# A change to a kernel

A Trainium2 kernel in raw Bass. Each change is traced through the code before it is run; then its result is given, and at the end why.

## The inputs

From the reference program:

~~~python
kernel_name = 'mk_gnn_preln_d1_gnn_r8_42dbf4'
_drawn_inputs = setup_inputs
def setup_inputs(seed: int=0):
    np.random.seed(seed)
    _w = jnp.asarray
    def _rec_inputs():
        import jax
        import jax.numpy as jnp
        _gk = jax.random.key(seed)
        x = -0.0003713 + 1 * jax.random.normal(jax.random.fold_in(_gk, 1), (12500, 128), jnp.float32)
        src = jax.random.randint(jax.random.fold_in(_gk, 2), (200000,), 0, 12500, jnp.int32)
        dst = jax.random.randint(jax.random.fold_in(_gk, 3), (200000,), 0, 12500, jnp.int32)
        _o = jnp.argsort(dst, stable=True)
        src = src[_o]
        dst = dst[_o]
        edge_weight = jax.random.uniform(jax.random.fold_in(_gk, 12), (200000,), jnp.float32, 0.0, 0.999999)
        return (x, src, dst, edge_weight)
    x, src, dst, edge_weight = _rec_inputs()
    def _L0_gnn_setup():
        import jax
        import jax.numpy as jnp
        import numpy as np
        N = 12500
        D = 128
        M = 200000
        TOPK = 16
        DECAY_LAMBDA = 1.0
        key = jax.random.key(seed)
        ks = jax.random.split(key, 7)
        scale = 1.0 / np.sqrt(D)
        return {'node_feats': jax.random.normal(ks[0], (N, D), jnp.float32), 'edge_index': jax.random.randint(ks[1], (2, M), 0, N, dtype=jnp.int64), 'edge_dt': jax.random.uniform(ks[2], (M,), jnp.float32), 'W_self': jax.random.normal(ks[3], (D, D), jnp.float32) * scale, 'W_msg': jax.random.normal(ks[4], (D, D), jnp.float32) * scale, 'W_Q': jax.random.normal(ks[5], (D, D), jnp.float32) * scale, 'W_K': jax.random.normal(ks[6], (D, D), jnp.float32) * scale}
    _L0_gnn_all = _L0_gnn_setup()
    _L0_gnn_in = {k: v for k, v in _L0_gnn_all.items() if k in ('W_self', 'W_msg', 'W_Q', 'W_K')}
    del _L0_gnn_all
    return {'x': x, 'src': src, 'dst': dst, 'edge_weight': edge_weight, 'L0_gnn_W_self': _L0_gnn_in['W_self'], 'L0_gnn_W_msg': _L0_gnn_in['W_msg'], 'L0_gnn_W_Q': _L0_gnn_in['W_Q'], 'L0_gnn_W_K': _L0_gnn_in['W_K']}
def setup_inputs(seed=0):
    import zlib
    import numpy as np
    out = dict(_drawn_inputs(seed))
    spreads = {}
    factors = {}
    for name, (base, spread) in spreads.items():
        noise = np.random.default_rng([zlib.crc32(name.encode()), seed]).standard_normal(out[name].shape)
        drawn = base * np.exp(spread * noise) if base else spread * noise
        out[name] = jnp.asarray(drawn.astype(out[name].dtype))
    for name, factor in factors.items():
        out[name] = (out[name] * factor).astype(out[name].dtype)
    return out
~~~

## The kernel

This version passes the check below. Parts that the changes do not touch are left out, as marked.

~~~python
import concourse.bass as bass
from concourse import mybir
from contextlib import ExitStack
class Line:
    def __init__(self, sem, names):
        self.sem, self.names = sem, names
        self.done = 0
    def mark(self, ins, b, name):
        at = b * len(self.names) + self.names.index(name)
        assert at == self.done, (b, name, self.done)
        self.done += 1
        ins.then_inc(self.sem, 1)
    def at(self, b, name):
        return b * len(self.names) + self.names.index(name) + 1
    def wait(self, eng, b, name):
        if b >= 0:
            eng.wait_ge(self.sem, self.at(b, name))
def gnn_kernel(nc, x, src, dst, ew, w_self, w_msg, w_q, w_k, out):
    f32, i32, bf16, i16 = mybir.dt.float32, mybir.dt.int32, mybir.dt.bfloat16, mybir.dt.int16
    ALU, ACT, AX = mybir.AluOpType, mybir.ActivationFunctionType, mybir.AxisListType
    N, D, M = 12500, 128, 200000
    NB, B = 125, 100
    T, TP, SLOT = 18, 18, 48
    DW = 3 * SLOT + 2
    CAP = T * 128
    RUN = 1600
    NR = M // RUN
    MP = M + CAP
    ROWS = 98
    SCALE = 1.0 / D ** 0.5
    NEG = -3.0e38
    TAKEN = -3.4e38
    LEAST = -2.0e38
    TINY = 1.0e-30
    EPS = 1e-5
    GG = [4, 4, 4, 2, 4]
    GQ = [4, 4, 4, 4, 2]
    OC = [0, 6, 12, 18]
    RED = [8, 10]
    GP = [5, 5, 4, 4]
    SURE = 16
    AHEAD = 4
    CH = [16, 16, 16, 14, 14, 12, 10]
    NCH = len(CH)
    C0 = [sum(CH[:c]) for c in range(NCH + 1)]
    RBC = 3
    CP = [4, 4, 4, 4, 4, 4, 3]
    H = nc.dram_tensor("H_table", [N, D], f32, kind="Internal").ap()
    D16 = nc.dram_tensor("D16_table", [1, MP], i16, kind="Internal").ap()
    META = nc.dram_tensor("META_table", [4, MP], f32, kind="Internal").ap()
    ctx = ExitStack()
    with ctx:
        def sb(name, shape, dt=f32):
            return ctx.enter_context(nc.sbuf_tensor(name, shape, dt))
        def pb(name):
            return ctx.enter_context(nc.psum_tensor(name, [128, 512], f32))
        def sem(name):
            return ctx.enter_context(nc.semaphore(name))
        iota = sb("iota", [128, 128])
        pidx = sb("pidx", [128, 1])
        ident = sb("ident", [128, 128])
        boff = sb("boff", [128, B])
        boffp = sb("boffp", [128, B])
        identb = sb("identb", [128, 128], bf16)
        thr = sb("thr", [128, 1])
        ones = sb("ones", [128, 1])
        wts = sb("wts", [128, 4, 128])
        A = sb("A", [128, 128])
        WsT = sb("WsT", [128, 128])
        WmT = sb("WmT", [128, 128])
        zc = sb("zc", [128, 1])
        epsc = sb("epsc", [128, 1])
        X = sb("X", [128, ROWS, 128])
        st6 = sb("st6", [128, ROWS, 6])
        mean = sb("mean", [128, ROWS])
        dif = sb("dif", [128, ROWS])
        var = sb("var", [128, ROWS])
        rstd = sb("rstd", [128, ROWS])
        nmr = sb("nmr", [128, ROWS])
        rawt = sb("rawi", [128, RUN + 1], i32)
        rawi = rawt[0:NR, :]
        rawd = sb("rawd", [NR, RUN + 1])
        ewtt = sb("ewt", [128, RUN])
        ewt = ewtt[0:NR, :]
        stt = sb("stt", [NR, RUN])
        carry = sb("carry", [NR, 1])
        cmask = sb("cmask", [NR, NR])
        ctmp = sb("ctmp", [NR, NR])
        pad = sb("pad", [4, CAP])
        pad16 = sb("pad16", [1, CAP], i16)
        dst16 = sb("dst16", [NR, RUN], i16)
        cnt1 = sb("cnt1", [128, 1])
        win = sb("win", [128, 1])
        wini = sb("wini", [128, 1], i32)
        cnt2 = sb("cnt2", [128, 1])
        rb = sb("rb", [128, 1])
        rbrow = sb("rbrow", [1, 128], i32)
        rbf = sb("rbf", [1, 128])
        alrow = sb("alrow", [1, 128], i32)
        alf = sb("alf", [1, 128])
        cprow = sb("cprow", [1, 128], i32)
        MR = [sb(f"MR{q}", [128, 128]) for q in range(2)]
        dec_ = [sb(f"dec{q}", [128, TP]) for q in range(3)]
        idx = [sb(f"idx{q}", [128, TP], i32) for q in range(3)]
        dB = [a[:, 0:T * 64].bitcast(i16) for a in (rawt, ewtt)]
        hb = [sb(f"hb{q}", [128, 128]) for q in range(2)]
        xb = [sb(f"xb{q}", [128, 128]) for q in range(2)]
        hT = [sb(f"hT{q}", [128, 128]) for q in range(5)]
        G3 = [sb(f"G3{q}", [128, 3, 128], bf16) for q in range(2)]
        Gr = sb("Gr", [128, 128])
        Et = [sb(f"E{q}", [128, T * 128]) for q in range(2)] + [
            X[:, a:a + T, :].rearrange("p t d -> p (t d)") for a in (26, 26 + T)]
        P = X[:, 26 + 2 * T:26 + 3 * T, :].rearrange("p t d -> p (t d)")
        junk = X[:, 26 + 3 * T:26 + 4 * T, :].rearrange("p t d -> p (t d)")
        OT = [sb(f"OT{q}", [128, T, 128], bf16) for q in range(3)]
        O = [sb(f"O{q}", [128, T * 128], bf16) for q in range(3)]
        D01 = [sb(f"D01{q}", [128, T, SLOT], bf16) for q in range(3)]
        Dm = sb("Dm", [128, T, DW], bf16)
        DmW = Dm[:, :, :].rearrange("p t c -> p (t c)").bitcast(f32).rearrange("p (t c) -> p t c", t=T)
        srct = sb("srct", [NR, RUN])
        dect = sb("dect", [NR, RUN])
        eid, neq, dec = Et[0][0:NR, 0:RUN], Et[1][0:NR, 0:RUN], dect[:, :]
        srcf = srct[:, :]
        srci = srcf.bitcast(i32)
        wrunt = sb("wrun", [128, RUN], i32)
        wjunkt = sb("wjunk", [128, RUN], bf16)
        wrun, wjunk = wrunt[:, :], wjunkt[:, :]
        s = sb("s", [128, TP])
        sd = [sb(f"sd{q}", [128, TP]) for q in range(2)]
        s2 = sb("s2", [128, TP, 2], bf16)
        s2w = s2[:, :, :].rearrange("p t k -> p (t k)").bitcast(f32)
        sr = sb("sr", [128, TP])
        w = sb("w", [128, TP])
        dx = sb("dx", [128, TP])
        ed = sb("ed", [128, TP])
        ge = sb("ge", [128, TP])
        gr = sb("gr", [128, TP])
        DEG = sb("DEG", [128, B])
        CNT = sb("CNT", [128, B])
        pen = sb("pen", [128, SLOT])
        Sm = sb("Sm", [128, SLOT])
        S2 = sb("S2", [128, SLOT])
        over = sb("over", [128, SLOT])
        v8 = sb("v8", [128, 16])
        neg = sb("neg", [128, 1])
        ex = sb("ex", [128, SLOT])
        wk = sb("wk", [128, SLOT])
        den = sb("den", [128, 1])
        rden = sb("rden", [128, 1])
        V = sb("V", [128, 3])
        Vr = sb("Vr", [128, 3])
        V3 = sb("V3", [128, 3, 3], bf16)
        we = sb("we", [128, TP, 3])
        Us = sb("Us", [128, 128])
        ob = [sb(f"ob{q}", [128, 128]) for q in range(2)]
        def weighted(b):
            return P if b < B - 1 else junk
        hot = X[:, 16, 0:B]
        hrow = X[0:1, 17:21, :].rearrange("p a b -> p (a b)")
        hgap, hnone, hlost = (X[0:1, k, :] for k in (21, 22, 23))
        hint = sb("hint", [1, B + 1], i32)
        bcol = sb("bcol", [128, 1])
        FM = sb("FM", [128, 4])
        fidx = sb("fidx", [128, 1], i32)
        fdl = sb("fdl", [128, 1])
        fs = sb("fs", [128, 2])
        tie = sb("tie", [128, 4])
        FE, FOT, FO, GF, DG, FW, FP, UA, EQ, KP, CU = (X[:, k, :] for k in range(11))
        C1, C2 = X[:, 12:14, :].rearrange("p a b -> p (a b)"), X[:, 14:16, :].rearrange("p a b -> p (a b)")
        FC = 16 + 128
        pAW = pb("pAW")
        pA, pW = pAW[:, 0:128], pAW[:, 128:128 + 9 * T].rearrange("p (t i v) -> p t i v", i=3, v=3)
        pBC = pb("pBC")
        pB, pC = pBC[:, 0:128], pBC[:, 128:256]
        pG = [pb(f"pG{g}") for g in range(3)]
        pS = pb("pS")
        pHM, pL = pS[:, 160:160 + TP], pS[:, 192:192 + TP]
        pU = pb("pU")
        pO = pU[:, 128:256]
        pT = pb("pT")
        def gx(g):
            return pG[g][:, :] if g < 3 else pS[:, 256:512] if g == 3 else pT[:, :]
        s_x = [sem(f"s_x{c}") for c in range(NCH)]
        s_w = sem("s_w")
        s_dst = sem("s_dst")
        s_src = sem("s_src")
        s_ew = sem("s_ew")
        s_io = sem("s_io")
        s_v = sem("s_v")
        s_a = sem("s_a")
        s_p = sem("s_p")
        s_run = sem("s_run")
        s_ht = sem("s_ht")
        s_mt = sem("s_mt")
        s_mr = [sem(f"s_mr{q}") for q in range(2)]
        s_db = [sem(f"s_db{q}") for q in range(2)]
        s_hb = [sem(f"s_hb{q}") for q in range(2)]
        s_xb = [sem(f"s_xb{q}") for q in range(2)]
        s_st = [sem(f"s_st{q}") for q in range(2)]
        s_g = sem("s_g")
        s_er = sem("s_er")
        s_gp = [sem(f"s_gp{k}") for k in range(AHEAD)]
        s_relay = sem("s_relay")
        s_fl = sem("s_fl")
        s_fg = sem("s_fg")
        s_tick = sem("s_tick")
        SEL = ["deg", "pen", "Shm", "Sl", "Sm", "m8a", "top", "mr1", "m8b", "thr", "cnt", "rec", "Vh", "Vr", "Vm", "Vl"]
        VM = Line(sem("VM"), [f"s{g}" for g in range(5)] + ["r0", "r1", "sd", "sh", "sr", "sm", "sl", "sw", "D"])
        VW = Line(sem("VW"), SEL + ["we", "dx", "ge", "gr", "w"])
        VF = Line(sem("VF"), ["fin"])
        VA = Line(sem("VA"), ["idx", "dec", "D01"])
        VB = Line(sem("VB"), ["Gr", "Gl"])
        VO = Line(sem("VO"), ["O0", "O1", "O2"])
        PG = Line(sem("PG"), ["Gx0", "Gx1", "Gx2", "Gx3"])
        PX = Line(sem("PX"), ["Gx4"])
        PT = Line(sem("PT"), [f"T{g}" for g in range(5)])
        PM = Line(sem("PM"), ["agg0", "agg1", "agg2", "agg3", "out"])
        PS_ = Line(sem("PSc"), ["Sc"])
        PW = Line(sem("PW"), ["Wx"])
        PA = Line(sem("PA"), ["mT"])
        PB = Line(sem("PB"), ["hT", "G"])
        LP = Line(sem("LP"), ["P2", "P3"])
        AC = Line(sem("AC"), ["cp"])
        AX_ = Line(sem("AX"), ["den"])
        AE = Line(sem("AE"), ["ed"])
        AT = Line(sem("AT"), [f"T{g}" for g in range(5)])
        AU = Line(sem("AU"), ["U"])
        AM = Line(sem("AM"), ["P0", "P1", "P2", "P3"])
        AB = Line(sem("AB"), ["hT", "Gh", "Gm"])
        g0 = [sum(GG[:g]) for g in range(5)]
        q0 = [sum(GQ[:g]) for g in range(5)]
        p0 = [sum(GP[:g]) for g in range(4)]
        def landed(eng, b, t):
            if b >= 0:
                k = t % AHEAD
                eng.wait_ge(s_gp[k], 16 * ((3 if k < 2 else 4) * b + t // AHEAD + (0 if k == 1 else 1)))
        class Once:
            def __init__(self, sm, names):
                self.sem, self.names, self.done = sm, names, 0
            def mark(self, ins, name):
                assert self.names[self.done] == name, (name, self.names[self.done])
                self.done += 1
                ins.then_inc(self.sem, 1)
            def wait(self, eng, name):
                eng.wait_ge(self.sem, self.names.index(name) + 1)
        vn = ["zero", "ident", "identb", "mr0", "rawd", "neq", "val", "scan", "c1", "winr", "win", "wini",
              "ctmp", "carry", "stt"]
        for c in range(NCH + 1):
            if c < NCH:
                vn += [f"{k}{c}" for k in ("bn", "sum", "dif", "mean", "sq", "m2", "var")]
            if c > 0:
                vn += [f"rstd{c - 1}", f"nmr{c - 1}"]
            if c == RBC:
                vn += ["cnt2", "rb"]
            if c == RBC + 1:
                vn += ["rbrow", "rbf", "al", "alf", "step", "cp"]
        vn += ["zero2"]
        VS = Once(s_v, vn)
        AS = Once(s_a, ["dec", "d16", "srcf", "A", "WsT", "WmT"] + ["sq0"] + [f"{k}{c - 1 + (k == 'sq')}" for c in range(1, NCH) for k in ("sq", "h")] + [f"h{NCH - 1}"])
        PS = Once(s_p, ["smp", "A", "WsT", "WmT", "last", "rb"])
        IO = Once(s_io, ["iota", "pidx", "boff", "boffp", "thr", "eid", "cmask", "pad", "pad16", "slot"] +
                  [f"{k}{c}" for c in range(NCH) for k in ("n", "h")])
        xr = x[0:127 * ROWS, :].rearrange("(p r) d -> p r d", r=ROWS)
        hr = H[0:127 * ROWS, :].rearrange("(p r) d -> p r d", r=ROWS)
        tail = N - ROWS
        first = 127 * ROWS - tail
        nht = sum(2 + (max(C0[c], first) < C0[c + 1]) for c in range(NCH))
        dst2 = dst.rearrange("(p r) -> p r", r=RUN)
        src2 = src.rearrange("(p r) -> p r", r=RUN)
        ew2 = ew.rearrange("(p r) -> p r", r=RUN)
        PARTS = [(0, 112), (112, 127)]
        R_ = slice(0, NB)
        def step(engine, fn, dmas=0):
            return ("step", engine, fn, dmas)
        def repeat(kind, steps):
            return (kind, None, steps, 0)
        def fetch(e, v):
            for k in (0, 1, 3):
                last = e.dma_start(FM[:, k:k + 1], META[k, bass.ds(v["e0"], 128)].rearrange("(p a) -> p a", a=1),
                                   allow_slow_non_contiguous=True).then_inc(s_fl, 16)
            return last
        SCORES = [
            step("SP", fetch, 3),
            step("DVE", lambda e, v: (e.tensor_copy(fidx[:, :], FM[:, 0:1]),
                                      e.tensor_tensor(fdl[:, :], FM[:, 1:2], bcol[:, :], ALU.subtract))[-1]),
            step("Pool", lambda e, v: e.indirect_dma_start(
                out=FE, out_offset=None, in_=H,
                in_offset=bass.IndirectOffsetOnAxis(ap=fidx[:, 0:1], axis=0)).then_inc(s_fg, 16), 1),
            step("DVE", lambda e, v: e.tensor_scalar(FOT, iota[:, :], fdl[:, 0:1], None, ALU.is_equal)),
            step("PE", lambda e, v: e.transpose(pA[R_, 0:128], FOT[:, R_], ident[:, :])),
            step("ACT", lambda e, v: e.activation(FO[R_, :], pA[R_, 0:128], ACT.Copy)),
            step("PE", lambda e, v: e.matmul(pB[:, 0:128], lhsT=FO[R_, :], rhs=GF[R_, :], start=True, stop=True)),
            step("DVE", lambda e, v: e.tensor_tensor_reduce(out=DG, in0=FE, in1=pB[:, 0:128], scale=1.0, scalar=0.0,
                                                            op0=ALU.mult, op1=ALU.add, accum_out=fs[:, 0:1])),
            step("DVE", lambda e, v: e.tensor_tensor(fs[:, 1:2], fs[:, 0:1], FM[:, 3:4], ALU.mult)),
            step("DVE", lambda e, v: e.tensor_scalar(DG, ident[:, :], fs[:, 1:2], None, ALU.mult)),
            step("PE", lambda e, v: e.matmul(pS[R_, 0:128], lhsT=FOT[:, R_], rhs=DG, start=True, stop=True)),
            step("DVE", lambda e, v: e.tensor_scalar(EQ[R_, :], FO[R_, :], 1.0, -NEG, ALU.subtract, ALU.mult)),
            step("DVE", lambda e, v: e.tensor_tensor(C1[R_, 16:FC], pS[R_, 0:128], EQ[R_, :], ALU.add)),
        ]
        BEST = [
            step("DVE", lambda e, v: e.max(v8[R_, 0:8], C1[R_, 0:FC])),
            step("DVE", lambda e, v: e.match_replace(C2[R_, 0:FC], v8[R_, 0:8], C1[R_, 0:FC], TAKEN)),
            step("DVE", lambda e, v: e.max(v8[R_, 8:16], C2[R_, 0:FC])),
            step("DVE", lambda e, v: e.tensor_copy(C1[R_, 0:16], v8[R_, 0:16])),
        ]
        MIX = [
            step("DVE", lambda e, v: (e.scalar_tensor_tensor(EQ[R_, :], C1[R_, 16:FC], v8[R_, 15:16], FO[R_, :], ALU.is_equal, ALU.mult),
                                      e.tensor_scalar(KP[R_, :], C1[R_, 16:FC], v8[R_, 15:16], None, ALU.is_gt))[-1]),
            step("DVE", lambda e, v: e.tensor_tensor_scan(CU[R_, :], EQ[R_, :], EQ[R_, :], tie[R_, 0:1], ALU.add, ALU.max)),
            step("DVE", lambda e, v: e.tensor_copy(tie[R_, 0:1], CU[R_, 127:128])),
            step("DVE", lambda e, v: e.scalar_tensor_tensor(EQ[R_, :], CU[R_, :], tie[R_, 1:2], EQ[R_, :], ALU.is_le, ALU.mult)),
            step("DVE", lambda e, v: e.tensor_tensor(KP[R_, :], KP[R_, :], EQ[R_, :], ALU.add)),
            step("ACT", lambda e, v: e.activation(FW[R_, :], C1[R_, 16:FC], ACT.Exp, bias=neg[R_, :])),
            step("DVE", lambda e, v: e.scalar_tensor_tensor(FW[R_, :], FW[R_, :], rden[R_, 0:1], KP[R_, :], ALU.mult, ALU.mult)),
            step("PE", lambda e, v: e.transpose(pB[:, R_], FW[R_, :], ident[R_, R_])),
            step("ACT", lambda e, v: e.activation(FP[:, R_], pB[:, R_], ACT.Copy)),
            step("PE", lambda e, v: e.matmul(pU[:, R_], lhsT=FE, rhs=FP[:, R_], start=True, stop=True)),
            step("DVE", lambda e, v: e.tensor_tensor(UA[:, R_], UA[:, R_], pU[:, R_], ALU.add)),
        ]
        HEAVY = [
            step("SP", lambda e, v: (e.dma_start(hb[0][R_, :], H[bass.ds(v["b"] * NB, NB), :]).then_inc(s_fl, 16),
                                     e.dma_start(xb[0][R_, :], x[bass.ds(v["b"] * NB, NB), :]).then_inc(s_fl, 16)), 2),
            step("DVE", lambda e, v: (e.memset(UA, 0.0), e.memset(C1[:, 0:16], NEG), e.memset(tie[:, 0:1], 0.0),
                                      e.tensor_copy(bcol[:, :], boff[:, bass.ds(v["b"], 1)]))[-1]),
            step("PE", lambda e, v: e.transpose(pB[:, R_], hb[0][R_, :], ident[R_, R_])),
            step("ACT", lambda e, v: e.activation(hT[0][:, R_], pB[:, R_], ACT.Copy)),
            step("PE", lambda e, v: e.matmul(pA[R_, 0:128], lhsT=hT[0][:, R_], rhs=A[:, :], start=True, stop=True)),
            step("ACT", lambda e, v: e.activation(GF[R_, :], pA[R_, 0:128], ACT.Copy)),
            repeat("edges", SCORES + BEST),
            step("DVE", lambda e, v: e.tensor_scalar(neg[R_, :], v8[R_, 0:1], -1.0, None, ALU.mult)),
            step("ACT", lambda e, v: e.activation(ex[R_, 0:16], v8[R_, 0:16], ACT.Exp, bias=neg[R_, :])),
            step("DVE", lambda e, v: e.tensor_scalar(wk[R_, 0:16], v8[R_, 0:16], v8[R_, 15:16], None, ALU.is_equal)),
            step("DVE", lambda e, v: e.tensor_reduce(tie[R_, 1:2], wk[R_, 0:16], AX.X, ALU.add)),
            step("DVE", lambda e, v: e.tensor_reduce(den[R_, :], ex[R_, 0:16], AX.X, ALU.add)),
            step("DVE", lambda e, v: e.reciprocal(rden[R_, :], den[R_, :])),
            repeat("edges", SCORES + MIX),
            step("PE", lambda e, v: (e.matmul(pO[R_, :], lhsT=hT[0][:, R_], rhs=WsT[:, :], start=True, stop=False),
                                     e.matmul(pO[R_, :], lhsT=UA[:, R_], rhs=WmT[:, :], start=False, stop=True))[-1]),
            step("DVE", lambda e, v: e.scalar_tensor_tensor(ob[0][R_, :], pO[R_, :], 0.0, xb[0][R_, :], ALU.max, ALU.add)),
            step("SP", lambda e, v: e.dma_start(out[bass.ds(v["b"] * NB, NB), :], ob[0][R_, :]).then_inc(s_fl, 16), 1),
        ]
        FLAGS = [
            step("DVE", lambda e, v: e.tensor_scalar(hot[R_, :], CNT[R_, :], float(SURE), None, ALU.is_gt)),
            step("DVE", lambda e, v: e.scalar_tensor_tensor(hot[R_, :], DEG[R_, :], float(SLOT), hot[R_, :], ALU.is_gt, ALU.max)),
            step("PE", lambda e, v: e.matmul(pS[0:1, 0:B], lhsT=ones[R_, :], rhs=hot[R_, :], start=True, stop=True)),
            step("DVE", lambda e, v: (e.tensor_scalar(hrow[:, 0:B], pS[0:1, 0:B], 0.0, None, ALU.is_gt),
                                      e.tensor_tensor(hrow[:, B:2 * B], rbf[0:1, 1:B + 1], alf[0:1, 0:B], ALU.subtract),
                                      e.tensor_tensor(hrow[:, 2 * B:3 * B], alf[0:1, 1:B + 1], alf[0:1, 0:B], ALU.subtract))[-1]),
            step("DVE", lambda e, v: (e.tensor_scalar(hgap[:, 1:B + 1], hrow[:, 2 * B:3 * B], float((T - 1) * 128), None, ALU.is_gt),
                                      e.tensor_scalar(hnone[:, 1:B + 1], hrow[:, 2 * B:3 * B], 0.0, None, ALU.is_equal),
# ... lines 352 to 360 left out
        CLOSE = [step("SP", None)]
        def relay(eng, me):
# ... lines 363 to 366 left out
            def held(sm, value):
                eng.wait_ge(sm, value)
                eng.sem_inc(s_tick, 1)
            def walk(steps):
                behind = 0
                for kind, engine, what, dmas in steps:
# ... lines 373 to 379 left out
                    if engine == me:
# ... lines 381 to 389 left out
                        if dmas > 0:
                            eng.reg_add(mine, mine, 16 * dmas)
                            held(s_fl if me == "SP" else s_fg, mine)
                            eng.sem_inc(s_relay, 1)
                        else:
                            ins.then_inc(s_relay, 1)
                    behind += 1
                if behind:
                    eng.reg_add(place, place, behind)
            def general():
                walk(CLOSE)
                held(s_relay, place)
                some = eng.value_load(hint[0:1, B:B + 1], min_val=0, max_val=B)
                with eng.If(some > 0):
                    with eng.Fori(0, B) as b:
                        v["b"] = b
                        this = eng.value_load(hint[0:1, bass.ds(b, 1)], min_val=0, max_val=1)
                        with eng.If(this > 0):
                            v["r0"] = eng.value_load(rbrow[0:1, bass.ds(b, 1)], min_val=0, max_val=M)
                            v["r1"] = eng.value_load(rbrow[0:1, bass.ds(b + 1, 1)], min_val=0, max_val=M)
                            walk(HEAVY)
# ... lines 411 to 426 left out
            def put(row, tile):
                eng.dma_start(META[row, 0:M].rearrange("(p r) -> p r", r=RUN), tile).then_inc(s_mt, 16)
# ... lines 429 to 439 left out
            IO.wait(eng, "slot")
            put(2, stt[:, :])
            def meta(b):
                q = b % 2
                PA.wait(eng, b - 2, "mT")
                r = eng.value_load(alrow[0:1, b:b + 1], min_val=0, max_val=M)
                for k in range(4):
                    eng.dma_start(MR[q][32 * k:32 * k + T, :],
                                  META[k, bass.ds(r, CAP)].rearrange("(t e) -> t e", e=128)).then_inc(s_mr[q], 16)
            def spread(b):
                q = b % 2
                VO.wait(eng, b - 2, "O2")
                r = eng.value_load(alrow[0:1, b:b + 1], min_val=0, max_val=M)
                eng.dma_start(dB[q][:, :], D16[0:1, bass.ds(r, CAP)].to_broadcast([128, CAP])).then_inc(s_db[q], 16)
            def load_h(b):
                q = b % 2
                PB.wait(eng, b - 2, "hT")
                eng.dma_start(hb[q][0:NB, :], H[b * NB:(b + 1) * NB, :]).then_inc(s_hb[q], 16)
            def load_x(b):
                q = b % 2
                VF.wait(eng, b - 2, "fin")
                eng.dma_start(xb[q][0:NB, :], x[b * NB:(b + 1) * NB, :]).then_inc(s_xb[q], 16)
            def store(b):
                VF.wait(eng, b, "fin")
                eng.dma_start(out[b * NB:(b + 1) * NB, :], ob[b % 2][0:NB, :]).then_inc(s_st[b % 2], 16)
            for c in range(NCH):
                a, z = C0[c], C0[c + 1]
                AS.wait(eng, f"h{c}")
                IO.wait(eng, f"h{c}")
                for p, q in PARTS:
                    eng.dma_start(hr[p:q, a:z, :], X[p:q, a:z, :]).then_inc(s_ht, 16)
                lo = max(a, first)
                if lo < z:
                    eng.dma_start(H[tail + lo:tail + z, :].rearrange("(p r) d -> p r d", p=1), X[127:128, lo:z, :]).then_inc(s_ht, 16)
                if c == NCH - 4:
                    VS.wait(eng, "mr0")
                    VS.wait(eng, "cp")
                    eng.wait_ge(s_mt, 16 * 7)
                    meta(0)
                if c == NCH - 3:
                    meta(1)
            AS.wait(eng, "dec")
            spread(0)
            spread(1)
            meta(2)
            meta(3)
            eng.wait_ge(s_ht, 16 * nht)
            load_h(0)
            load_h(1)
            load_h(2)
            spread(2)
            for j in range(B):
                if j + 4 < B:
                    meta(j + 4)
                if j + 3 < B:
                    load_h(j + 3)
                if j + 3 < B:
                    spread(j + 3)
                load_x(j)
                if j >= 2:
                    store(j - 2)
            store(B - 2)
            store(B - 1)
            eng.wait_ge(s_st[0], 16 * (B // 2))
            eng.wait_ge(s_st[1], 16 * (B // 2))
            walk, general = relay(eng, "SP")
            walk(FLAGS)
            general()
        @block.gpsimd
        def _(eng):
            small = dict(allow_small_or_imprecise_dtypes=True)
            IO.mark(eng.iota(iota[:, :], pattern=[[1, 128]], base=0, channel_multiplier=0, **small), "iota")
            IO.mark(eng.iota(pidx[:, :], pattern=[[0, 1]], base=0, channel_multiplier=1, **small), "pidx")
            IO.mark(eng.iota(boff[:, :], pattern=[[NB, B]], base=0, channel_multiplier=0, **small), "boff")
            IO.mark(eng.iota(boffp[:, :], pattern=[[NB, B]], base=0, channel_multiplier=1, **small), "boffp")
            IO.mark(eng.iota(thr[:, :], pattern=[[0, 1]], base=0, channel_multiplier=NB, **small), "thr")
            IO.mark(eng.iota(eid, pattern=[[1, RUN]], base=0, channel_multiplier=RUN, **small), "eid")
            IO.mark(eng.iota(cmask[:, :], pattern=[[-1, NR]], base=0, channel_multiplier=1, **small), "cmask")
            VS.wait(eng, "wini")
            eng.indirect_dma_start(out=wrun, out_offset=None, in_=dst2,
                                   in_offset=bass.IndirectOffsetOnAxis(ap=wini[:, 0:1], axis=0)).then_inc(s_run, 16)
            IO.mark(eng.iota(pad[:, :], pattern=[[0, CAP]], base=0, channel_multiplier=-1, **small), "pad")
            IO.mark(eng.iota(pad16[:, :], pattern=[[0, CAP]], base=-1, channel_multiplier=0, **small), "pad16")
            VS.wait(eng, "stt")
            IO.mark(eng.tensor_tensor(stt[:, :], eid, stt[:, :], ALU.subtract), "slot")
            for c in range(NCH):
                VS.wait(eng, f"nmr{c}")
                for r in range(C0[c], C0[c] + CP[c]):
                    last = eng.tensor_scalar(X[:, r, :], X[:, r, :], rstd[:, r:r + 1], nmr[:, r:r + 1], ALU.mult, ALU.add)
                IO.mark(last, f"n{c}")
                IO.wait(eng, f"n{c}")
                rows = X[:, C0[c]:C0[c] + CP[c], :]
                IO.mark(eng.tensor_scalar(rows, rows, 0.0, None, ALU.max), f"h{c}")
            VS.wait(eng, "cp")
            VS.wait(eng, "zero")
            eng.wait_ge(s_ht, 16 * nht)
            def gather(b, t, signal):
                q = b % 4
                return eng.indirect_dma_start(
                    out=Et[q][:, t * 128:(t + 1) * 128], out_offset=None, in_=H,
                    in_offset=bass.IndirectOffsetOnAxis(ap=idx[b % 3][:, t:t + 1], axis=0)).then_inc(signal, 16)
            total = eng.alloc_register("total")
            eng.reg_mov(total, 0)
            def edges_of(b):
                r0 = eng.value_load(alrow[0:1, b:b + 1], min_val=0, max_val=M)
                r1 = eng.value_load(alrow[0:1, b + 1:b + 2], min_val=0, max_val=M)
                return eng.snap(r1 - r0, min_val=0, max_val=M)
            n = edges_of(0)
            for b in range(B):
                VA.wait(eng, b, "idx")
                PM.wait(eng, b - 4, "agg3")
                if b == 2:
                    VS.wait(eng, "zero2")
                AC.wait(eng, b - 4, "cp")
                for t in range(SURE, T):
                    landed(eng, b - 1, t - AHEAD)
                    with eng.If(n > (t - 1) * 128):
                        gather(b, t, s_g)
                        eng.reg_add(total, total, 16)
                eng.reg_add(total, total, 16)
                for t in range(1 if b else 0, SURE):
                    if t < AHEAD:
                        landed(eng, b - 1, SURE - AHEAD + t)
                    elif t == AHEAD and b > 0:
                        landed(eng, b - 1, SURE - AHEAD)
                    elif t == AHEAD + 1:
                        eng.wait_ge(s_g, total)
                        eng.sem_inc(s_er, 1)
                    else:
                        landed(eng, b, t - AHEAD)
                    gather(b, t, s_g if t == 1 else s_gp[t % AHEAD])
                if b + 1 < B:
                    n = edges_of(b + 1)
            walk, general = relay(eng, "Pool")
            walk(FLAGS)
            general()
        @block.vector
        def _(eng):
            for q in range(2):
                eng.memset(Et[q][:, 16 * 128:], 0.0)
            eng.memset(zc[:, :], 0.0)
            eng.memset(epsc[:, :], EPS)
            eng.memset(ones[:, :], 1.0)
            eng.memset(s[:, :], 0.0)
            eng.memset(Dm[:, :, 3 * SLOT:], 1.0)
            VS.mark(eng.memset(rawi[0:1, 0:1], -1), "zero")
            IO.wait(eng, "pidx")
            VS.mark(eng.tensor_scalar(ident[:, :], iota[:, :], pidx[:, 0:1], None, ALU.is_equal), "ident")
            VS.mark(eng.tensor_scalar(identb[:, :], iota[:, :], pidx[:, 0:1], None, ALU.is_equal), "identb")
            eng.memset(MR[0][:, :], 0.0)
            VS.mark(eng.memset(MR[1][:, :], 0.0), "mr0")
            eng.wait_ge(s_dst, 32)
            VS.wait(eng, "zero")
            VS.mark(eng.tensor_copy(rawd[:, :], rawi[:, :]), "rawd")
            VS.wait(eng, "rawd")
            VS.mark(eng.tensor_tensor(neq, rawd[:, 1:], rawd[:, 0:RUN], ALU.not_equal), "neq")
            VS.wait(eng, "neq")
            IO.wait(eng, "cmask")
            VS.mark(eng.tensor_tensor(neq, neq, eid, ALU.mult), "val")
            VS.wait(eng, "val")
            VS.mark(eng.tensor_tensor_scan(stt[:, :], neq, neq, 0.0, ALU.max, ALU.max), "scan")
            PS.wait(eng, "smp")
            VS.mark(eng.tensor_scalar(wjunk[:, 0:NR], pG[0][:, 0:NR], thr[:, 0:1], 0.0, ALU.is_lt, ALU.add,
                                      accum_out=cnt1[:, :]), "c1")
            VS.wait(eng, "c1")
            VS.mark(eng.tensor_scalar(win[:, :], cnt1[:, :], -1.0, 0.0, ALU.add, ALU.max), "winr")
            VS.wait(eng, "winr")
            VS.mark(eng.tensor_scalar(rb[:, :], win[:, :], float(RUN), None, ALU.mult), "win")
            VS.mark(eng.tensor_copy(wini[:, :], win[:, :]), "wini")
            PS.wait(eng, "last")
            VS.mark(eng.scalar_tensor_tensor(ctmp[:, :], cmask[:, :], 0.0, pG[1][0:NR, 0:NR], ALU.is_gt, ALU.mult), "ctmp")
            VS.wait(eng, "ctmp")
            VS.mark(eng.tensor_reduce(carry[:, :], ctmp[:, :], AX.X, ALU.max), "carry")
            VS.wait(eng, "carry")
            VS.mark(eng.tensor_scalar(stt[:, :], stt[:, :], carry[:, 0:1], None, ALU.max), "stt")
            def stats(c):
                a, z = C0[c], C0[c + 1]
                eng.wait_ge(s_x[c], 48)
                for r in range(a, z):
                    last = eng.bn_stats(st6[:, r, :], X[:, r, :])
                VS.mark(last, f"bn{c}")
                VS.wait(eng, f"bn{c}")
                me, mo = st6[:, a:z, 1], st6[:, a:z, 4]
                VS.mark(eng.tensor_tensor(mean[:, a:z], me, mo, ALU.add), f"sum{c}")
                VS.mark(eng.tensor_tensor(dif[:, a:z], me, mo, ALU.subtract), f"dif{c}")
                VS.wait(eng, f"dif{c}")
                VS.mark(eng.tensor_scalar(mean[:, a:z], mean[:, a:z], 0.5, None, ALU.mult), f"mean{c}")
                VS.mark(eng.tensor_tensor(dif[:, a:z], dif[:, a:z], dif[:, a:z], ALU.mult), f"sq{c}")
                VS.mark(eng.tensor_tensor(var[:, a:z], st6[:, a:z, 2], st6[:, a:z, 5], ALU.add), f"m2{c}")
                VS.wait(eng, f"m2{c}")
                VS.mark(eng.scalar_tensor_tensor(var[:, a:z], dif[:, a:z], D / 4.0, var[:, a:z], ALU.mult, ALU.add), f"var{c}")
            def norms(c):
                a, z = C0[c], C0[c + 1]
                AS.wait(eng, f"sq{c}")
                VS.mark(eng.reciprocal(rstd[:, a:z], rstd[:, a:z]), f"rstd{c}")
                VS.wait(eng, f"rstd{c}")
                VS.mark(eng.scalar_tensor_tensor(nmr[:, a:z], mean[:, a:z], -1.0, rstd[:, a:z], ALU.mult, ALU.mult), f"nmr{c}")
            for c in range(NCH + 1):
                if c < NCH:
                    stats(c)
                if c > 0:
                    norms(c - 1)
                if c == RBC:
                    eng.wait_ge(s_run, 16)
                    VS.wait(eng, "wini")
                    VS.mark(eng.tensor_scalar(wjunk, wrun, thr[:, 0:1], 0.0, ALU.is_lt, ALU.add,
                                              accum_out=cnt2[:, :]), "cnt2")
                    VS.wait(eng, "cnt2")
                    VS.mark(eng.tensor_tensor(rb[:, :], rb[:, :], cnt2[:, :], ALU.add), "rb")
                if c == RBC + 1:
                    PS.wait(eng, "rb")
                    VS.mark(eng.tensor_copy(rbrow[:, :], pU[0:1, 0:128]), "rbrow")
                    VS.mark(eng.tensor_copy(rbf[:, :], pU[0:1, 0:128]), "rbf")
                    VS.wait(eng, "rbrow")
                    VS.mark(eng.tensor_scalar(alrow[:, :], rbrow[:, :], -128, None, ALU.bitwise_and), "al")
                    VS.wait(eng, "al")
                    VS.mark(eng.tensor_copy(alf[:, :], alrow[:, :]), "alf")
                    VS.mark(eng.tensor_tensor(cprow[:, 1:B + 1], alrow[:, 1:B + 1], alrow[:, 0:B], ALU.subtract), "step")
                    VS.wait(eng, "step")
                    VS.mark(eng.tensor_scalar(cprow[:, 1:B + 1], cprow[:, 1:B + 1], (T - 1) * 128, None, ALU.min), "cp")
            R = slice(0, NB)
            def own(line, b, name, ins):
                line.mark(ins, b, name)
                line.wait(eng, b, name)
            def prep_meta(b):
                q = b % 3
                PA.wait(eng, b, "mT")
                yield VA.mark(eng.tensor_copy(idx[q][:, :], pA[:, 0:TP]), b, "idx")
                yield VA.mark(eng.tensor_copy(dec_[q][:, :], pA[:, 96:96 + TP]), b, "dec")
                yield VA.mark(eng.tensor_tensor(D01[q][:, :, :], iota[:, 0:SLOT].unsqueeze(1).to_broadcast([128, T, SLOT]),
                                                pA[:, 64:64 + TP].unsqueeze(2).to_broadcast([128, T, SLOT]),
                                                ALU.is_equal), b, "D01")
            def rest_of_g(b):
                AB.wait(eng, b, "Gh")
                VB.wait(eng, b - 1, "Gl")
                yield VB.mark(eng.tensor_tensor(Gr[R, :], pB[R, :], G3[b % 2][R, 0, :], ALU.subtract), b, "Gr")
                AB.wait(eng, b, "Gm")
                yield VB.mark(eng.tensor_tensor(G3[b % 2][R, 2, :], Gr[R, :], G3[b % 2][R, 1, :], ALU.subtract), b, "Gl")
            def nodes_of(b):
                q = b % 2
                eng.wait_ge(s_db[q], 16 * (b // 2 + 1))
                PW.wait(eng, b - 3, "Wx")
                for k in range(3):
                    yield VO.mark(eng.tensor_scalar(O[b % 3][:, OC[k] * 128:OC[k + 1] * 128], dB[q][:, OC[k] * 128:OC[k + 1] * 128],
                                                    boffp[:, b:b + 1], None, ALU.is_equal), b, f"O{k}")
            def finish(b):
                q = b % 2
                PM.wait(eng, b, "out")
                eng.wait_ge(s_xb[q], 16 * (b // 2 + 1))
                if b >= 2:
                    eng.wait_ge(s_st[q], 16 * (b // 2))
                yield VF.mark(eng.scalar_tensor_tensor(ob[q][R, :], pO[R, :], 0.0, xb[q][R, :], ALU.max, ALU.add), b, "fin")
            def scores(b):
                for g in range(5):
                    if g == 0:
                        eng.wait_ge(s_er, b + 1)
                    for t in range(max(g0[g], 0 if b == 0 else 2), min(g0[g] + GG[g], SURE)):
                        if t != 1:
                            landed(eng, b, t)
                    if g < 4:
                        PG.wait(eng, b, f"Gx{g}")
                    else:
                        PX.wait(eng, b, "Gx4")
                    c0, n = g0[g] * 128, GG[g] * 128
# ... lines 704 to 707 left out
                for k in range(2):
                    n = RED[k]
                    VM.wait(eng, b, "s1" if k == 0 else "s4")
                    yield VM.mark(eng.tensor_reduce(s[:, t:t + n], junk[:, t * 128:(t + n) * 128].rearrange("p (t d) -> p t d", d=128),
                                                    AX.X, ALU.add), b, f"r{k}")
# ... lines 713 to 726 left out
            def spread_scores(b):
                PS_.wait(eng, b - 1, "Sc")
                VM.wait(eng, b, "sw")
                eng.tensor_tensor(DmW[:, :, 0:SLOT], D01[b % 3][:, :, :],
                                  pHM.unsqueeze(2).to_broadcast([128, T, SLOT]), ALU.mult)
                yield
                yield VM.mark(eng.tensor_tensor(Dm[:, :, 2 * SLOT:3 * SLOT], D01[b % 3][:, :, :],
                                                pL.unsqueeze(2).to_broadcast([128, T, SLOT]), ALU.mult), b, "D")
            def choose(b):
                def sel(name, ins):
                    VW.mark(ins, b, name)
                def after(name):
                    VW.wait(eng, b, name)
# ... lines 740 to 771 left out
            def weights(b):
                eng.wait_ge(PW.sem, PW.at(b, "Wx"))
                yield VW.mark(eng.tensor_reduce(we[:, :, :], pW.rearrange("p t i v -> p t v i"), AX.X, ALU.add), b, "we")
                VW.wait(eng, b, "we")
                yield VW.mark(eng.tensor_tensor(dx[:, :], sd[b % 2][:, :], we[:, :, 0], ALU.add), b, "dx")
                yield VW.mark(eng.tensor_tensor(ge[:, :], sd[b % 2][:, :], we[:, :, 1], ALU.is_ge), b, "ge")
                VW.wait(eng, b, "ge")
                yield VW.mark(eng.tensor_tensor(gr[:, :], ge[:, :], we[:, :, 2], ALU.mult), b, "gr")
                eng.wait_ge(AE.sem, AE.at(b, "ed"))
                AM.wait(eng, b - 1, "P3")
                VW.wait(eng, b, "gr")
                yield VW.mark(eng.tensor_tensor(w[:, :], gr[:, :], ed[:, :], ALU.mult), b, "w")
            def run(*parts):
                parts = list(parts)
                while parts:
                    parts = [p for p in parts if next(p, "end") != "end"]
            def then(*parts):
                for p in parts:
                    yield from p
            def some(b, part):
                return part(b) if 0 <= b < B else iter(())
            run(prep_meta(0))
            run(prep_meta(1))
# ... lines 795 to 800 left out
            for b in range(B + 2):
# ... lines 802 to 804 left out
                now = then(some(b, scores), some(b, split_scores))
                for _ in range(3 if b < B else 0):
                    next(now)
                run(now, picks, some(b + 2, prep_meta))
# ... lines 809 to 812 left out
                if b == B:
# ... lines 814 to 822 left out
                    walk(FLAGS[2:])
                else:
                    run(some(b - 2, finish))
                run(later_g)
# ... lines 827 to 829 left out
        def _(eng):
# ... lines 831 to 852 left out
            def turn(b):
                PM.wait(eng, b - 5, "out")
                eng.wait_ge(PB.sem, PB.at(b, "hT"))
                AB.mark(eng.activation(hT[b % 5][:, 0:NB], pC[:, 0:NB], ACT.Copy), b, "hT")
            def split(b):
                q = b % 2
                eng.wait_ge(PB.sem, PB.at(b, "G"))
                PG.wait(eng, b - 2, "Gx3")
                PX.wait(eng, b - 2, "Gx4")
                AB.mark(eng.activation(G3[q][0:NB, 0, :], pB[0:NB, :], ACT.Copy), b, "Gh")
            def split_rest(b):
                VB.wait(eng, b, "Gr")
                AB.mark(eng.activation(G3[b % 2][0:NB, 1, :], Gr[0:NB, :], ACT.Copy), b, "Gm")
            def turned_nodes(b, g):
                eng.wait_ge(PT.sem, PT.at(b, f"T{g}"))
                AT.mark(eng.activation(OT[b % 3][:, q0[g]:q0[g] + GQ[g], :].rearrange("p t n -> p (t n)"),
                                       pT[:, 0:GQ[g] * 128], ACT.Copy), b, f"T{g}")
            def share(b):
                for t in range(SURE - AHEAD, SURE):
                    landed(eng, b - 1, t)
                eng.wait_ge(s_er, b)
                PM.wait(eng, b - 4, "agg3")
                at = eng.value_load(cprow[0:1, b:b + 1], min_val=0, max_val=(T - 1) * 128)
                AC.mark(eng.activation(Et[b % 4][:, 0:128], Et[(b - 1) % 4][:, bass.ds(at, 128)], ACT.Copy), b - 1, "cp")
            VS.wait(eng, "cp")
            def mixed(b):
                PM.wait(eng, b, "agg3")
                AU.mark(eng.activation(Us[:, 0:NB], pU[:, 0:NB], ACT.Copy), b, "U")
            def best(b):
                eng.wait_ge(VW.sem, VW.at(b, "m8b"))
                AX_.mark(eng.activation(ex[0:NB, 0:16], v8[0:NB, :], ACT.Exp, bias=V[0:NB, 0:1], accum_out=den[0:NB, :]), b, "den")
            def above(b):
                eng.wait_ge(VW.sem, VW.at(b, "dx"))
                AE.mark(eng.activation(ed[:, :], dx[:, :], ACT.Exp), b, "ed")
            def shares_of(c, g):
                for t in range(p0[g], p0[g] + GP[g]):
                    last = eng.activation(weighted(c)[:, t * 128:t * 128 + NB], OT[c % 3][:, t, 0:NB], ACT.Copy, scale=w[:, t:t + 1])
                AM.mark(last, c, f"P{g}")
# ... lines 891 to 896 left out
            for b in range(B + 2):
# ... lines 898 to 922 left out
                for g in range(4):
                    if 0 <= c < B and (c < B - 1 or g < 2):
                        shares_of(c, g)
            walk, general = relay(eng, "ACT")
# ... lines 927 to 929 left out
        def _(eng):
# ... lines 931 to 943 left out
            def prep_a(b):
                q = b % 2
                eng.wait_ge(s_mr[q], 64 * (b // 2 + 1))
                VA.wait(eng, b - 1, "D01")
                PA.mark(eng.transpose(pA, MR[q][:, :], ident[:, :]), b, "mT")
            def turn(b):
                q = b % 2
                eng.wait_ge(s_hb[q], 16 * (b // 2 + 1))
                VB.wait(eng, b - 1, "Gr")
                PB.mark(eng.transpose(pC[:, 0:NB], hb[q][0:NB, :], ident[0:NB, 0:NB]), b, "hT")
            def project(b):
                AB.wait(eng, b, "hT")
                PB.mark(eng.matmul(pB[0:NB, :], lhsT=hT[b % 5][:, 0:NB], rhs=A[:, :], start=True, stop=True), b, "G")
            def expand(b, g):
                for k in range(GG[g]):
                    t = g0[g] + k
                    for i in range(3):
                        last = eng.matmul(gx(g)[:, k * 128:(k + 1) * 128], lhsT=O[b % 3][0:NB, t * 128:(t + 1) * 128],
                                          rhs=G3[b % 2][0:NB, i, :], start=(i == 0), stop=(i == 2))
                return last
            def turn_nodes(b, g):
                if g == 0:
                    VM.wait(eng, b - 1, "s4")
                else:
                    AT.wait(eng, b, f"T{g - 1}")
                for k in range(GQ[g]):
                    t = q0[g] + k
                    last = eng.matmul(pT[:, k * 128:(k + 1) * 128], lhsT=O[b % 3][0:NB, t * 128:(t + 1) * 128],
                                      rhs=identb[0:NB, :], start=True, stop=True)
                PT.mark(last, b, f"T{g}")
            def output(d):
                AU.wait(eng, d, "U")
                eng.matmul(pO[0:NB, :], lhsT=hT[d % 5][:, 0:NB], rhs=WsT[:, :], start=True, stop=False)
                PM.mark(eng.matmul(pO[0:NB, :], lhsT=Us[:, 0:NB], rhs=WmT[:, :], start=False, stop=True), d, "out")
            def gather_weights(b):
                VW.wait(eng, b, "Vl")
                VW.wait(eng, b - 1, "we")
                for t in range(T):
                    last = eng.matmul(pW[:, t, :, :].rearrange("p i v -> p (i v)"), lhsT=O[b % 3][0:NB, t * 128:(t + 1) * 128],
                                      rhs=V3[0:NB, :, :].rearrange("p i v -> p (i v)"), start=True, stop=True)
                PW.mark(last, b, "Wx")
            def aggregate(d):
                VF.wait(eng, d - 1, "fin")
                for g in range(4):
                    if d < B - 1 or g < 2:
                        AM.wait(eng, d, f"P{g}")
                    else:
                        LP.wait(eng, 0, f"P{g}")
                    for t in range(p0[g], p0[g] + GP[g]):
                        last = eng.matmul(pU[:, 0:NB], lhsT=Et[d % 4][:, t * 128:(t + 1) * 128], rhs=weighted(d)[:, t * 128:t * 128 + NB],
                                          start=(t == 0), stop=(t == T - 1))
                    PM.mark(last, d, f"agg{g}")
            def scatter_scores(b):
                VM.wait(eng, b, "D")
                for t in range(T):
                    last = eng.matmul(pS[:, 0:3 * SLOT + 1], lhsT=OT[b % 3][:, t, :], rhs=Dm[:, t, 0:3 * SLOT + 1], start=(t == 0), stop=(t == T - 1))
                PS_.mark(last, b, "Sc")
# ... lines 1001 to 1057 left out
_INS = ["x", "src", "dst", "edge_weight", "L0_gnn_W_self", "L0_gnn_W_msg", "L0_gnn_W_Q", "L0_gnn_W_K"]
def kernel(**inputs):
# ... lines 1060 to 1065 left out
    for name in _INS:
        a = _np.ascontiguousarray(inputs[name])
        arrays[f"in_{name}"] = a
        args.append(nc.dram_tensor(f"in_{name}", a.shape, _mybir.dt.from_np(a.dtype), kind="ExternalInput").ap())
    args.append(nc.dram_tensor("out_0", (12500, 128), _mybir.dt.float32, kind="ExternalOutput").ap())
# ... lines 1071 to 1074 left out
~~~

## The check

Each version is built for the chip and then run in the instruction-level simulator with its race detector on. The run must end, and the outputs must be finite and agree with the reference within bounds. A version can fail by a data race, a semaphore race, a deadlock, NaN or inf, wrong values, a read of memory that it has not written, or a refusal by the build. The simulator fills memory that was never written with NaN and refuses most reads of bytes that still belong to an earlier tile.

## Change 1, to the kernel above

~~~diff
--- before.py
+++ after.py
@@ -39,7 +39,7 @@
     RED = [8, 10]
     GP = [5, 5, 4, 4]
     SURE = 16
-    AHEAD = 4
+    AHEAD = 8
     CH = [16, 16, 16, 14, 14, 12, 10]
     NCH = len(CH)
     C0 = [sum(CH[:c]) for c in range(NCH + 1)]
@@ -233,7 +233,7 @@
         def landed(eng, b, t):
             if b >= 0:
                 k = t % AHEAD
-                eng.wait_ge(s_gp[k], 16 * ((3 if k < 2 else 4) * b + t // AHEAD + (0 if k == 1 else 1)))
+                eng.wait_ge(s_gp[k], 16 * ((1 if k < 2 else 2) * b + t // AHEAD + (0 if k == 1 else 1)))
         class Once:
             def __init__(self, sm, names):
                 self.sem, self.names, self.done = sm, names, 0
@@ -552,21 +552,18 @@
                     VS.wait(eng, "zero2")
                 AC.wait(eng, b - 4, "cp")
                 for t in range(SURE, T):
-                    landed(eng, b - 1, t - AHEAD)
                     with eng.If(n > (t - 1) * 128):
                         gather(b, t, s_g)
                         eng.reg_add(total, total, 16)
                 eng.reg_add(total, total, 16)
                 for t in range(1 if b else 0, SURE):
-                    if t < AHEAD:
-                        landed(eng, b - 1, SURE - AHEAD + t)
-                    elif t == AHEAD and b > 0:
-                        landed(eng, b - 1, SURE - AHEAD)
-                    elif t == AHEAD + 1:
+                    if t >= AHEAD and t != AHEAD + 1:
+                        landed(eng, b - 1 if t == AHEAD and b else b, t - AHEAD if t > AHEAD or b == 0 else AHEAD)
+                    elif t != 1:
+                        landed(eng, b - 1, t + AHEAD)
+                    if t == 5:
                         eng.wait_ge(s_g, total)
                         eng.sem_inc(s_er, 1)
-                    else:
-                        landed(eng, b, t - AHEAD)
                     gather(b, t, s_g if t == 1 else s_gp[t % AHEAD])
                 if b + 1 < B:
                     n = edges_of(b + 1)
~~~

### Trace

1. The hunks in order.
 - Constants: `AHEAD` goes from 4 to 8. `s_gp` becomes eight semaphores, and every `% AHEAD`, `// AHEAD` and `SURE - AHEAD` changes value (`SURE - AHEAD` is now 8).
 - `landed`: the per-batch multiplier goes from 3/4 to 1/2. This touches waits on `s_gp[k]` in Pool, in DVE `scores` and in ACT `share`.
 - Pool loop: the `landed` before the conditional gathers t=16,17 is removed. The waits before gathers t=0..15 are rewritten. The `s_g` wait stays at t=5, now as a literal. Buffers involved are `Et[b % 4]` and `idx[b % 3]`.

2. Semaphore supply. Four semaphores are added. The printed list is seven `s_x`, fourteen for the mr/db/hb/xb/st pairs and others, eight `s_gp` and some thirty lines, which stays below 100. The Trainium skill gives 256 per NeuronCore. The list comprehension over `range(AHEAD)` creates indices 0..7, so `s_gp[t % AHEAD]` is always in range. This closes.

3. Increments per semaphore. The line is `gather(b, t, s_g if t == 1 else s_gp[t % AHEAD])`, 16 per gather, with t from 0 (b=0) or 1 (b>0) to 15.
 - k=0: batch 0 gives t=0,8 (32). Each later batch gives only t=8 (16).
 - k=1: t=1 goes to `s_g`, so only t=9 counts: 16 per batch, batch 0 included.
 - k=2..7: t=k and t=k+8: 32 per batch.

4. Does the new formula match those counts?
 - k=0: `landed(0,0)` = 16·(0+0+1)=16. `landed(0,8)`=32. `landed(1,8)`=16·(1+1+1)=48, and the sum is 32+16=48. `landed(99,8)`=16·101=1616, and the sum is 32+99·16=1616.
 - k=1: `landed(0,9)`=16·(0+1+0)=16. `landed(1,9)`=32. `landed(99,9)`=1600, and the sum is 100·16.
 - k=2: `landed(0,2)`=16, `landed(0,10)`=32, `landed(1,2)`=16·(2+0+1)=48, `landed(99,10)`=16·200=3200.
 For t in 0..15 the multipliers are right. The formula is only meaningful for a t that a gather really uses.

5. Batch 0 in the Pool loop.
 - t=0: the first arm needs t>=8, so the second runs `landed(-1, 8)`, which does nothing. t=1: no wait, signal `s_g`. t=2..7: `landed(-1, ...)`, nothing.
 - t=5: `wait_ge(s_g, total)`. `total` holds 16 for t=1 plus 16 per conditional gather taken. All of those were issued before, so it is met, and `s_er` becomes 1.
 - t=8: first arm, b=0, so the argument is t-8=0: `landed(0,0)`=16, met by gather 0.
 - t=9: `t != AHEAD + 1` is false, so control goes to `elif t != 1`, which is true: `landed(-1, 17)`, nothing. The gather adds 16 to `s_gp[1]`.
 - t=10..15: `landed(0,2)`..`landed(0,7)`, each 16, each met by an issued gather.
 Batch 0 issues everything.

6. Batch 1, up to t=8. t=1 has no wait; `s_g` was drained at batch 0's t=5, so only batch 1's own gathers are in flight on it. t=2..7 wait `landed(0,10)`..`landed(0,15)`, 32 each, all issued. t=5 waits `s_g` for batch 1's own total. t=8 waits `landed(0,8)`=32 on `s_gp[0]`, issued in batch 0. All met.

7. Batch 1, t=9. Which arm runs, and with what argument? `if t >= AHEAD and t != AHEAD + 1` fails for 9. `elif t != 1` holds, so `landed(eng, b - 1, t + AHEAD)` becomes `landed(eng, 0, 17)`. Then k = 17 % 8 = 1, and the value is 16·(1·0 + 17//8 + 0) = 16·2 = 32. `s_gp[1]` holds 16 from batch 0's t=9. The next increment of `s_gp[1]` is the gather of batch 1, t=9, which stands directly behind this wait on the same Pool stream. The wait asks for the increment it blocks.

8. Could another instruction supply the missing 16? t=16,17 signal `s_g`, and t=1 signals `s_g`. `gather` is local to the Pool block and is the only printed user of `s_gp` as a signal. `relay` on Pool uses `s_fg`, `s_tick` and `s_relay`, and comes only after the batch loop. DVE and ACT only wait on `s_gp` through `landed`. DVE `scores(1)` itself waits `landed(1, 9)` = 32, the same value, so it also stops. Nothing closes the gap. The skill says semaphore waits are made on the issuing sequencer before dispatch, so Pool cannot pass this point.

9. The removed waits before t=16,17. Is a semaphore shared unsafely there? They signal `s_g`, whose earlier increments were all awaited at the previous batch's t=5. Their `Et` destination is guarded by `PM.wait(eng, b - 4, "agg3")` and `AC.wait(eng, b - 4, "cp")`, both kept. `idx[b % 3]` is guarded by `VA.wait(eng, b, "idx")`. No fault in this place.

10. ACT `share(b)` now loops t=8..15 with `landed(b-1, t)`, the last use of every s_gp semaphore in the batch, plus `s_er` >= b for t=1 and the conditional ones. For b=1 these are 32, 16 and 32 on k=0, 1 and 2..7, all reachable from batch 0. The copy source is fully landed. In DVE `scores(0)`, `s_gp[0]` >= 16 cannot be met by t=8 instead of t=0, because t=8 is issued after `landed(0,0)`. The body of `scores` is partly left out, but the `landed` loop is printed.

11. Weighing. Batch 0's gathers are consistent, with sound counts and orderings. At batch 1, t=9 Pool waits for `s_gp[1]` >= 32 with only 16 ever delivered. This depends on no data and no schedule. The build or the simulator should therefore find a stall, before any output of batch 1 exists. No race or wrong value was found that comes earlier. The forecast is a deadlock.

Verdict before the run: it deadlocks (chance of passing: 2 in 100).

### Result

The version deadlocked.

~~~text
DeadlockException: Deadlock detected!
simulate(): machine quiescent with 41 timeline(s) still parked — deadlock:
  core 0 I-15592: parked on SemWait { wait: SyncWait { sync_type: semaphore, id: 131, ant_name: Some("s_gp1"), wait_mode: sem_ge_imm, wait_value: Some(32), wait_reg: None }, receive_overhead_ns: 11 }
  core 0 I-26531: parked on SemWait { wait: SyncWait { sync_type: semaphore, id: 150, ant_name: Some("PT"), wait_mode: sem_ge_imm, wait_value: Some(11), wait_reg: None }, receive_overhead_ns: 8 }
  core 0 I-33758: parked on SemWait { wait: SyncWait { sync_type: semaphore, id: 142, ant_name: Some("VM"), wait_mode: sem_ge_imm, wait_value: Some(19), wait_reg: None }, receive_overhead_ns: 29 }
~~~

## Trying a fix

Step 7 found it: `s_gp1` parked at 32 is `landed(eng, 0, 17)`; the line names no engine, and `scores(1)` awaits that value too. PT 11 and VM 19 follow downstream. Gather 9 must await its semaphore's previous user, tile 9 of batch `b - 1`, in the shared arm.

~~~diff
--- before.py
+++ after.py
@@ -561,5 +561,5 @@
                         landed(eng, b - 1 if t == AHEAD and b else b, t - AHEAD if t > AHEAD or b == 0 else AHEAD)
                     elif t != 1:
-                        landed(eng, b - 1, t + AHEAD)
+                        landed(eng, b - 1, t if t > AHEAD else t + AHEAD)
                     if t == 5:
                         eng.wait_ge(s_g, total)
~~~

Only t=9 reaches that arm above `AHEAD`. Its wait becomes 16·b on `s_gp[1]`, exactly what the b earlier gathers supply, and batch 0 still waits for nothing. Each increment then follows the one that other waiters count, so no semaphore race opens. The other waits match step 4. The remaining risk is the larger number of gathers in flight, since batch b can start tiles 16, 17 and 1 over eight older ones, and code left out that may lean on the old depth. Chance of passing: 86 in 100.

The patched version passed the check.

The run confirms that the printed change passes with the new wait before gather 9; the patched version was not run on a chip. The patch cures the fault: the wait asks only for increments issued earlier and keeps one gather in flight on that semaphore. It keeps the depth of 8 and gives up nothing of the change. No printed place shows the same slip. The removed waits were not tested alone.

## Why change 1 failed

A wait placed ahead of its only supplier on one in-order stream can never be met; this rule comes from the code. Before the change, t = `AHEAD + 1` took the `s_g` branch and never reached a `landed`, while t=1 waited there for `landed(b - 1, 13)`, the previous use of that slot's semaphore. A chip would hang too (not run).

The trace in hindsight. The forecast was right, and by the real cause. Step 7 decided it, and step 8 ruled out another supplier. Step 2 is false in its count: "fourteen for the mr/db/hb/xb/st pairs and others" should be ten for the pairs plus seventeen others, 27; "some thirty lines" is 22. With seven `s_x` and eight `s_gp` the total is 64, so its conclusion of below 100 stands. The deadlock did not test step 9's claim about the removed waits, though the patched version also lacks them and passed. Steps 8 and 10 leaned on the partly omitted `scores`, but its `landed` loop is printed.

To carry over. When a prefetch depth changes and waits are keyed by slot modulo that depth, evaluate each wait for the special slots (here t=9, whose partner t=1 signals another semaphore) in the first batch and the second, and check that every increment it needs, from whatever stream, can be issued without first passing that wait.
